# A change to a kernel

A Trainium2 kernel in raw Bass. Each change is traced through the code before it is run; then its result is given, and at the end why.

## The inputs

From the reference program:

~~~python
kernel_name = 'mk_decoder_postln_d1_seqx_r4_3c7790'
~~~

The reference program's inputs, by name, type and shape:

~~~text
x: float32 [4, 1024, 256]
ctx_768: float32 [4, 77, 192]
mask_BxS_bk0: bool [4, 1024]
L0_attn_Wqkv: float32 [768, 256]
L0_attn_Wout: float32 [256, 256]
L0_attn_Wpos: float32 [16, 4]
L0_attn_coeffs: float32 [4, 101]
L0_xattn_Wq: float32 [256, 256]
L0_xattn_Wkv: float32 [512, 192]
L0_ffn_Wg: float32 [8, 256]
L0_ffn_W1: float32 [8, 512, 256]
L0_ffn_b1: float32 [8, 512]
L0_ffn_A1: float32 [8, 16, 256]
L0_ffn_B1: float32 [8, 512, 16]
L0_ffn_W2: float32 [8, 256, 512]
L0_ffn_b2: float32 [8, 256]
L0_ffn_A2: float32 [8, 16, 512]
L0_ffn_B2: float32 [8, 256, 16]
L0_ffn_W3: float32 [8, 512, 256]
L0_ffn_b3: float32 [8, 512]
L0_ffn_A3: float32 [8, 16, 256]
L0_ffn_B3: float32 [8, 512, 16]
~~~

## The kernel

This version passes the check below. Parts that the changes do not touch are left out, as marked.

~~~python
import math
from contextlib import ExitStack
import numpy as np
import concourse.bass as bass
from concourse import mybir
F32 = mybir.dt.float32
BF16 = mybir.dt.bfloat16
I32 = mybir.dt.int32
U8 = mybir.dt.uint8
ALU = mybir.AluOpType
ACT = mybir.ActivationFunctionType
AXX = mybir.AxisListType.X
RMAX = bass.bass_isa.ReduceOp.max
P = 128
B, S, D = 4, 1024, 256
T = B * S
# ... lines 17 to 22 left out
CH = 512
NCH = T // CH
# ... lines 25 to 34 left out
TT = CH // P
NTT = T // P
E_, HID, R = 8, 512, 16
EPS = 1e-5
# ... lines 39 to 42 left out
        def sb(name, shape, dt=F32):
            return ctx.enter_context(nc.sbuf_tensor("pt_" + name, shape, dt))
        def sem(name):
            return ctx.enter_context(nc.semaphore("pt_" + name))
# ... lines 47 to 57 left out
        loaded, mm, copied, stored, exp_done = (sem(n) for n in ("loaded", "mm", "copied", "stored", "exp_done"))
        block = ctx.enter_context(nc.Block())
        @block.sync
        def _(sp):
            sp.dma_start(coeffs[:, :], io["coeffs"]).then_inc(loaded, 16)
            sp.dma_start(wpos[:, :], io["wposT"]).then_inc(loaded, 16)
            sp.dma_start(ramp[:, :], io["ramp"]).then_inc(loaded, 16)
            sp.dma_start(onehot[:, :], io["onehot"]).then_inc(loaded, 16)
            sp.wait_ge(copied, 4)
            sp.dma_start(io["line"], line[:, :]).then_inc(stored, 16)
            sp.wait_ge(exp_done, 1)
            sp.dma_start(io["factor_line"], factor[:, :]).then_inc(stored, 16)
            sp.wait_ge(stored, 32)
        @block.tensor
        def _(pe):
            pe.wait_ge(loaded, 64)
            nc.tensor.matmul(ps_small[:TAPS, 0, :H], coeffs[:, :], wpos[:, :], start=True, stop=True).then_inc(mm, 1)
            pe.wait_ge(copied, 1)
            nc.tensor.matmul(ps_small[:RES, 1, :H], ramp[:, :], combined[:, :], start=True, stop=True).then_inc(mm, 1)
            pe.wait_ge(copied, 2)
            for n in range(4):
                last = nc.tensor.matmul(ps_line[:, n, :], table[:, :], onehot[:, n * 512:(n + 1) * 512],
                                        start=True, stop=True)
            last.then_inc(mm, 1)
        @block.vector
        def _(dve):
            dve.wait_ge(mm, 1)
            nc.vector.tensor_copy(combined[:, :], ps_small[:TAPS, 0, :H]).then_inc(copied, 1)
            dve.wait_ge(mm, 2)
            nc.vector.tensor_copy(table[:, :], ps_small[:RES, 1, :H]).then_inc(copied, 1)
            dve.wait_ge(mm, 3)
            flat = ps_line[:, :, :].rearrange("h a b -> h (a b)")
            nc.vector.reduce_max(peak[:, :], flat[:, 0:2 * S - 1], AXX).then_inc(copied, 1)
            dve.wait_ge(copied, 3)
            nc.vector.tensor_scalar(line[:, :], flat, peak[:, 0:1], 4.0, ALU.subtract, ALU.mult).then_inc(copied, 1)
        @block.scalar
        def _(act):
            load_cross_constants(act, io, cc, cs)
            act.wait_ge(copied, 4)
            nc.scalar.activation(factor[:, :], line[:, :], ACT.Exp, scale=0.25).then_inc(exp_done, 1)
# ... lines 98 to 105 left out
        def sb(name, shape, dt=F32):
            return ctx.enter_context(nc.sbuf_tensor("qp_" + name, shape, dt))
        def sem(name):
            return ctx.enter_context(nc.semaphore("qp_" + name))
# ... lines 110 to 132 left out
        block = ctx.enter_context(nc.Block())
# ... lines 134 to 261 left out
        def _(pool):
            def low_parts(c):
                for u in range(4):
                    pool.wait_ge(mid_done, 4 * c + u + 1)
                    nc.gpsimd.tensor_tensor(parts[u][:, 2, :], rest[u][:, :], parts[u][:, 1, :],
                                            ALU.subtract).then_inc(lo_done, 1)
            with pool.Fori(0, NCH) as c:
                low_parts(c)
            pool.wait_ge(kmax_steps, 2)
            nc.gpsimd.partition_all_reduce(k_max[:, 1:2], k_max[:, 0:1], P, RMAX).then_inc(kmax_steps, 1)
            cross_setup_pool(nc, pool, cs)
# ... lines 273 to 280 left out
def self_attention(nc, io, cc):
    with ExitStack() as ctx:
        def sb(name, shape, dt=F32):
            return ctx.enter_context(nc.sbuf_tensor("sa_" + name, shape, dt))
        def sem(name):
            return ctx.enter_context(nc.semaphore("sa_" + name))
        RING, LAG = 4, 3
# ... lines 288 to 300 left out
        loaded = [sem(f"loaded{i}") for i in range(2)]
        strips_loaded = [sem(f"strips_loaded{i}") for i in range(2)]
        factors_loaded = [sem(f"factors_loaded{i}") for i in range(2)]
        sum_scores, factor_scores, added, exp_done, factor_exp, weighted, pv_done = (
            sem(n) for n in ("sum_scores", "factor_scores", "added", "exp_done", "factor_exp", "weighted", "pv_done"))
        o_copied = sem("o_copied")
        o_stored = [sem(f"o_stored{i}") for i in range(2)]
        block = ctx.enter_context(nc.Block())
# ... lines 309 to 313 left out
        def _(sp):
            def load(m):
                hg, b, i = m // B, m % B, m % 2
                if m >= 2:
                    sp.wait_ge(pv_done, STEPS * (m - 1))
                sp.dma_start(q[i][0:ROWS, :, :], rows_of(io["qstack"], hg, b, 0, ROWS)).then_inc(loaded[i], 16)
                sp.dma_start(q[i][ROWS:ROWS + 1, :, :], rows_of(io["qstack"], hg, b, ROWS, 1)).then_inc(loaded[i], 16)
                sp.dma_start(k[i][0:ROWS, :, :], rows_of(io["kstack"], hg, b, 0, ROWS)).then_inc(loaded[i], 16)
                sp.dma_start(v[i][:, :, :], vsrc[b, hg]).then_inc(loaded[i], 16)
# ... lines 323 to 354 left out
        def _(pe):
# ... lines 356 to 392 left out
        def _(dve):
# ... lines 394 to 427 left out
        def _(act):
            def exp_of_scores(s):
# ... lines 430 to 432 left out
                nc.scalar.activation(probs[s % RING][:, 2:4, :], ps_factor[:, :, :], ACT.Exp,
                                     scale=0.25).then_inc(factor_exp, 1)
            def exp_of_sums(s):
                heads = 2 if is_factor(s, 1) else HPG
                act.wait_ge(added, sums_before(s, 0) + heads // 2)
                nc.scalar.activation(probs[s % RING][:, 0:heads, :], probs[s % RING][:, 0:heads, :], ACT.Exp,
                                     scale=0.25).then_inc(exp_done, 1)
# ... lines 440 to 445 left out
        def _(pool):
            for s in range(NSTEP):
                hg, ih, jt = s // (B * STEPS), (s // JT) % IH, s % JT
                c1 = STRIP - (ih * CH + (JT - 1 - jt) * P)
                if s % (B * STEPS) == 0:
                    pool.wait_ge(factors_loaded[hg % 2], 16 * (hg // 2 + 1))
                if is_factor(s, 1):
                    pool.wait_ge(factor_exp, factors_before(s) + 1)
                    nc.gpsimd.tensor_tensor(probs[s % RING][:, 2:4, :], probs[s % RING][:, 2:4, :],
                                            factors[hg % 2][:, :, c1 - CH:c1][:, :, ::-1], ALU.mult).then_inc(weighted, 1)
class CrossSpace:
    def __init__(self, arena):
        self.arena, self.used = arena, 0
# ... lines 459 to 467 left out
def cross_constants(nc, ctx):
    arena = ctx.enter_context(nc.sbuf_tensor("arena", [P, ARENA], F32))
    space = CrossSpace(arena)
    cc = {
# ... lines 472 to 478 left out
        "w_loaded": ctx.enter_context(nc.semaphore("cross_w_loaded")),
        "den_loaded": ctx.enter_context(nc.semaphore("den_loaded")),
        "rec_done": ctx.enter_context(nc.semaphore("rec_done")),
        "rec_stored": ctx.enter_context(nc.semaphore("rec_stored")),
        "oc0_loaded": ctx.enter_context(nc.semaphore("oc0_loaded")),
        "x10_loaded": ctx.enter_context(nc.semaphore("x10_loaded")),
    }
    return cc
def cross_setup_space(nc, ctx):
    def sb(name, shape, dt=F32):
        return ctx.enter_context(nc.sbuf_tensor("cs_" + name, shape, dt))
# ... lines 490 to 492 left out
        "parity": sb("parity", [P, 2]), "same16": sb("same16", [P, P]), "mask8": sb("mask8", [P, NTT], U8),
# ... lines 494 to 503 left out
    for dst, name in ((cs["ctx_a"], "ctxT_a"), (cs["ctx_b"], "ctxT_b"), (cs["wkv_a"], "wkvT_a"),
                      (cs["wkv_b"], "wkvT_b"), (cs["parity"], "parity"), (cs["same16"], "same16"),
                      (cs["mask8"], "mask"), (cc["ident"], "ident"),
                      (cc["block8"], "block8")):
        act.dma_start(dst[:, :], io[name]).then_inc(cc["w_loaded"], 16)
    for dst, name in ((cc["wout"], "woutT"), (cc["wq"], "wqT"), (cc["wg"], "wgT")):
# ... lines 510 to 589 left out
def moments_of(dve, nc, stats_done, stats_count, stats, moments, halves_done, before, done):
    gap = moments[:, :, 2]
    spread = moments[:, :, 3]
# ... lines 593 to 602 left out
PAIRS = H // 2
# ... lines 604 to 606 left out
def cross_block(nc, io, cc, x2_all, logits):
    with ExitStack() as ctx:
        def sb(name, shape, dt=F32):
            return ctx.enter_context(nc.sbuf_tensor("cb_" + name, shape, dt))
        def sem(name):
            return ctx.enter_context(nc.semaphore("cb_" + name))
        wout, wq, wg, ident, ones, mask = (cc[n] for n in ("wout", "wq", "wg", "ident", "ones", "mask"))
# ... lines 614 to 625 left out
        stats = [sb(f"stats{i}", [P, TT, 6]) for i in range(2)]
        moments = [sb(f"moments{i}", [P, TT, 4]) for i in range(2)]
        rstd = [sb(f"rstd{i}", [P, TT]) for i in range(2)]
        rstd_masked = [sb(f"rstd_masked{i}", [P, TT]) for i in range(2)]
        exponent = sb("exponent", [P, TT])
        eps = sb("eps", [P, TT])
# ... lines 632 to 648 left out
        dve_done, var_done, rstd_done, rstd_masked_done = (
            sem(n) for n in ("dve_done", "var_done", "rstd_done", "rstd_masked_done"))
        var2_done, rstd2_done, normed2, verdict, counted = (
            sem(n) for n in ("var2_done", "rstd2_done", "normed2", "verdict", "counted"))
        block = ctx.enter_context(nc.Block())
        @block.sync
        def _(sp):
# ... lines 656 to 669 left out
        def _(pe):
# ... lines 671 to 696 left out
            def logits_of(n, j):
# ... lines 698 to 703 left out
                for h in range(2):
                    rows = slice(32 * (2 * i + h), 32 * (2 * i + h) + 32)
# ... lines 706 to 708 left out
            def outputs(n, g):
# ... lines 710 to 713 left out
                for h in range(HPG):
                    head = HPG * g + h
# ... lines 716 to 737 left out
            def gate(n):
                pe.wait_ge(post_drained, POST * n + GATE)
                for t in range(TT):
                    for k in range(KT):
                        last = nc.tensor.matmul(ps_post[:, t * E_:(t + 1) * E_], x2T[:, k, t * P:(t + 1) * P],
                                                wg[:, k, :], start=(k == 0), stop=(k == KT - 1))
                last.then_inc(post_filled, 1)
# ... lines 745 to 780 left out
        def _(act):
            def exponentials(n, j):
                k, a, i = pair_heads(j)
                use, head = PAIRS * n + j, 8 * k + 4 * i + a
# ... lines 785 to 787 left out
                nc.scalar.activation(pT[:, head:head + 3:2, :], ps_l[use % 2][:NK, :, :], ACT.Exp,
                                     bias=neg_shift[:NK, 0:1], scale=HD ** -0.5).then_inc(exp_done, 1)
# ... lines 790 to 824 left out
        def _(dve):
            done = [0]
            def counted_step(instruction):
                done[0] += 1
                instruction.then_inc(dve_done, 1)
                return done[0]
            nc.vector.memset(exponent[:, :], -0.5)
            nc.vector.memset(eps[:, :], EPS).then_inc(set_up, 1)
            def moments_of_tiles(last, stats, moments, done_at):
                gap, spread = moments[:, :, 2], moments[:, :, 3]
                dve.wait_ge(dve_done, last)
                gap_at = counted_step(nc.vector.tensor_tensor(gap, stats[:, :, 1], stats[:, :, 4], ALU.subtract))
                counted_step(nc.vector.tensor_tensor(moments[:, :, 0:2], stats[:, :, 1:3], stats[:, :, 4:6], ALU.add))
                dve.wait_ge(dve_done, gap_at)
                spread_at = counted_step(nc.vector.scalar_tensor_tensor(out=spread, in0=gap, scalar=0.25, in1=gap,
# ... lines 840 to 903 left out
            for n in range(NCH):
                if n >= 1:
                    divide(n - 1)
                    summed = add_x1(n - 1)
# ... lines 908 to 925 left out
            summed = add_x1(NCH - 1)
# ... lines 927 to 939 left out
        def _(pool):
            def scale(n):
# ... lines 942 to 975 left out
def exact_attention(nc, io, cc, x2_all, logits):
    with ExitStack() as ctx:
        def sb(name, shape, dt=F32):
            return ctx.enter_context(nc.sbuf_tensor("ex_" + name, shape, dt))
        def sem(name):
            return ctx.enter_context(nc.semaphore("ex_" + name))
        flag = cc["flag"]
        wout, wq, wg, mask, k_pad, v_all = (cc[n] for n in ("wout", "wq", "wg", "mask", "k_pad", "v_all"))
        ident = cc["ident"]
# ... lines 985 to 1016 left out
        stats = sb("stats", [P, TT, 6])
        moments = sb("moments", [P, TT, 4])
        root = sb("root", [P, TT])
        rstd = sb("rstd", [P, TT])
# ... lines 1021 to 1039 left out
        block = ctx.enter_context(nc.Block())
# ... lines 1041 to 1044 left out
        def _(sp):
# ... lines 1046 to 1076 left out
        def _(pe):
# ... lines 1078 to 1174 left out
        def _(dve):
            needed = dve.value_load(flag[0:1, 0:1], min_val=0, max_val=1)
            with dve.If(needed > 0):
# ... lines 1178 to 1219 left out
                with dve.Fori(0, B) as b:
                    for c in range(2):
                        n = 2 * b + c
                        done = [0]
                        def step(instruction):
                            done[0] += 1
                            instruction.then_inc(chunk_steps, 1)
                            dve.wait_ge(chunk_steps, STEPS_PER_CHUNK * n + done[0])
                        def normalise(src, dst, moment):
# ... lines 1229 to 1292 left out
        def _(act):
            needed = act.value_load(flag[0:1, 0:1], min_val=0, max_val=1)
            with act.If(needed > 0):
# ... lines 1296 to 1305 left out
                with act.Fori(0, NCH) as n:
                    act.wait_ge(dve_phase, DVE_PHASES * n + VAR[0])
                    nc.scalar.activation(root[:, :], moments[:, :, 1], ACT.Sqrt).then_inc(act_phase, 1)
                    act.wait_ge(pe_phase, PE_PHASES * n + X1_TURNED)
                    nc.scalar.activation(xT[:, 0, :], ps_o[0][:, :], ACT.Copy)
                    nc.scalar.activation(xT[:, 1, :], ps_o[1][:, :], ACT.Copy).then_inc(act_phase, 1)
                    act.wait_ge(pe_phase, PE_PHASES * n + Q_READY)
                    nc.scalar.activation(qT[:, :, :], ps_s[1][:, :, :], ACT.Copy, scale=HD ** -0.5).then_inc(act_phase, 1)
# ... lines 1314 to 1327 left out
                    nc.scalar.activation(root[:, :], moments[:, :, 1], ACT.Sqrt).then_inc(act_phase, 1)
                    act.wait_ge(pe_phase, PE_PHASES * n + X2_TURNED)
                    nc.scalar.activation(x2T[:, 0, :], ps_o[0][:, :], ACT.Copy)
                    nc.scalar.activation(x2T[:, 1, :], ps_o[1][:, :], ACT.Copy).then_inc(act_phase, 1)
# ... lines 1332 to 1338 stand in the diff
        def sem(name):
            return ctx.enter_context(nc.semaphore("ro_" + name))
        tri = sb("tri", [P, P])
        ones = sb("ones", [P, P])
# ... lines 1343 to 1349 stand in the diff
        slot_hot = [space.take(P, PIECE, NT) for i in range(2)]
        place_i = sb("place_i", [P, 2, 2, NTT], I32)
        slot, lane = sb("slot", [P, 2, NTT]), sb("lane", [P, 2, NTT])
        factors = [space.take(P, FAC) for i in range(2)]
# ... lines 1354 to 1358 left out
        place = sb("place", [P, 2, NTT])
        passed = sb("passed", [1, NT, E_])
        owner = sb("owner", [1, NT])
        ps_c = [ctx.enter_context(nc.psum_tensor(f"ro_c{i}", [P, NTT, E_], F32)) for i in range(2)]
        ps_m = [ctx.enter_context(nc.psum_tensor(f"ro_m{i}", [P, HID], F32)) for i in range(6)]
        const_loaded, w_loaded, bias_loaded = sem("const_loaded"), sem("w_loaded"), sem("bias_loaded")
        factors_loaded = [sem(f"factors_loaded{i}") for i in range(2)]
        chosen, counted, exp_done, steps = sem("chosen"), sem("counted"), sem("exp_done"), sem("steps")
        difference, hot, reversed_, x2_stored = sem("difference"), sem("hot"), sem("reversed"), sem("x2_stored")
        valued = sem("valued")
        low_rank, merged, cleared = sem("low_rank"), sem("merged"), sem("cleared")
        block = ctx.enter_context(nc.Block())
# ... lines 1371 to 1377 stand in the diff
                sp.dma_start(factors[i][0:R, :], io["factors"][i]).then_inc(factors_loaded[i], 16)
            sp.dma_start(io["x2_rows"].rearrange("(t p) d -> p t d", p=P), x2_all[:, :, :]).then_inc(x2_stored, 16)
            for dst, name in ((w1, "w1T"), (w3, "w3T"), (w2, "w2T")):
                sp.dma_start(dst[:, :, :, :], io[name].rearrange("e (k p) n -> p e k n", p=P)).then_inc(w_loaded, 16)
            sp.dma_start(b13[:, :, :, :].rearrange("p e a h -> p (e a h)"),
                         bass.AP(io["b13"].tensor, 0, [[0, P], [1, E_ * 2 * HID]])).then_inc(bias_loaded, 16)
            sp.dma_start(ident[:, :], io["ident"]).then_inc(bias_loaded, 16)
            with sp.Fori(0, E_ // 2 - 1) as pair:
                for i in range(2):
                    sp.wait_ge(low_rank, 6 * (2 * pair + i) + 6)
                    sp.dma_start(factors[i][0:R, :], io["factors"][2 * pair + i + 2]).then_inc(factors_loaded[i], 16)
            sp.wait_ge(bias_loaded, 32)
            sp.wait_ge(x2_stored, 16)
# ... lines 1391 to 1397 stand in the diff
            into = ps_c[0][:, :, :].rearrange("p t e -> p (t e)")[:, 0:NT]
            for piece in range(2 * NTT // PIECE):
                pe.wait_ge(hot, piece + 1)
                pe.wait_ge(valued, piece + 1)
# ... lines 1402 to 1405 left out
            with pe.Fori(0, E_ // 2) as pair:
                for i in range(2):
                    pe.wait_ge(factors_loaded[i], 16 * pair + 16)
                    f = factors[i]
                    for n in range(6):
                        pe.wait_ge(merged, 6 * (2 * pair + i) + n + 1)
# ... lines 1412 to 1422 left out
        def _(act):
            act.wait_ge(difference, 1)
            nc.scalar.activation(e2[:, :], top2[:, :], ACT.Exp).then_inc(exp_done, 1)
        @block.vector
        def _(dve):
            done = [0]
            def step(instruction):
                done[0] += 1
                instruction.then_inc(steps, 1)
                dve.wait_ge(steps, done[0])
            def over_experts(a):
                return a.unsqueeze(2).to_broadcast([P, NTT, E_])
            def over_tiles(a):
                return a.unsqueeze(1).to_broadcast([P, NTT, E_])
            def pick(values, top, onehot):
                step(nc.vector.tensor_reduce(top, values, AXX, ALU.max))
                step(nc.vector.tensor_tensor(equal[:, :, :], values, over_experts(top), ALU.is_equal))
# ... lines 1440 to 1446 stand in the diff
            pick(rest[:, :, :], top2[:, :], second[:, :, :])
            nc.vector.tensor_tensor(equal[:, :, :], first[:, :, :], second[:, :, :], ALU.add).then_inc(chosen, 1)
            nc.vector.tensor_tensor(top2[:, :], top2[:, :], top1[:, :], ALU.subtract).then_inc(difference, 1)
# ... lines 1450 to 1455 left out
            src, dst = total, run
            for shift in (1, 2, 4, 8, 16):
                nc.vector.tensor_copy(dst[:, 0:shift, :], src[:, 0:shift, :])
                step(nc.vector.tensor_tensor(dst[:, shift:, :], src[:, shift:, :], src[:, :NTT - shift, :], ALU.add))
                src, dst = dst, (run2 if dst is run else run)
# ... lines 1461 to 1470 left out
            step(nc.vector.tensor_scalar(b[:, :], b[:, :], float(P), None, ALU.mult))
            step(nc.vector.tensor_tensor(key[:, :, :], src[:, :, :], total[:, :, :], ALU.subtract))
            step(nc.vector.tensor_tensor(key[:, :, :], ps_c[0][:, :, :], key[:, :, :], ALU.add))
            step(nc.vector.tensor_tensor(key[:, :, :], key[:, :, :], over_tiles(b[:, :]), ALU.add))
# ... lines 1475 to 1481 stand in the diff
            step(nc.vector.scalar_tensor_tensor(out=lane[:, :, :], in0=slot[:, :, :], scalar=-float(P),
                                                in1=place[:, :, :], op0=ALU.mult, op1=ALU.add))
            for piece in range(2 * NTT // PIECE):
                n, cut, i = piece // 8, slice(piece % 8 * PIECE, (piece % 8 + 1) * PIECE), piece % 2
                if piece >= 2:
                    dve.wait_ge(reversed_, piece - 1)
# ... lines 1488 to 1493 left out
            step(nc.vector.tensor_tensor(passed[:, :, :], slots[0:1, :].unsqueeze(2).to_broadcast([1, NT, E_]),
                                         last_tile[0:1, :].unsqueeze(1).to_broadcast([1, NT, E_]), ALU.is_ge))
            step(nc.vector.tensor_reduce(owner[:, :], passed[:, :, :], AXX, ALU.add))
# ... lines 1497 to 1504 stand in the diff
                    target = (w1, w3, w2)[n // 2]
                    if n < 4:
                        into = target[:, e, n % 2, :]
                    else:
                        into = target[:, e, 2 * (n - 4):2 * (n - 4) + 2, :].rearrange("p a d -> p (a d)")
                    dve.wait_ge(low_rank, 6 * e + n + 1)
                    nc.vector.tensor_tensor(into, ps_m[n][:, :], into, ALU.add).then_inc(merged, 1)
        @block.gpsimd
# ... lines 1513 to 1526 stand in the diff
        def sem(name):
            return ctx.enter_context(nc.semaphore("xp_" + name))
        KH = HID // P
        b2 = sb("b2", [P, E_, D])
        b2_loaded = sem("b2_loaded")
# ... lines 1532 to 1543 left out
        y_stored = [sem(f"y_stored{i}") for i in range(2)]
        (x_turned, x_copied, h_ready, biased, silu_done, g_done, g_turned, g_copied, y_ready, y_done) = (
            sem(n) for n in ("x_turned", "x_copied", "h_ready", "biased", "silu_done", "g_done", "g_turned",
                             "g_copied", "y_ready", "y_done"))
        block = ctx.enter_context(nc.Block())
        LOOPED = NT - 4
        def pipeline(eng, head, body, tail):
            head()
            with eng.Fori(0, LOOPED // 2) as pair:
                for i in range(2):
                    body(2 * pair + 1 + i, 1 + i)
            tail()
        @block.sync
# ... lines 1557 to 1580 stand in the diff
            def turn_x(s, parity, pair):
                pe.wait_ge(x_loaded[parity % 2], 16 * pair + 16)
                pe.wait_ge(x_copied, s)
# ... lines 1584 to 1600 left out
            def out(s, parity):
                e = pe.value_load(tile_expert[0:1, bass.ds(s, 1)], min_val=0, max_val=E_ - 1)
                pe.wait_ge(g_copied, s + 1)
                pe.wait_ge(y_done, 1 + s)
                for k in range(KH):
                    last = nc.tensor.matmul(ps_y[:, 0:D], gT[parity % 2][:, k, :], w2[:, e, k, :],
                                            start=(k == 0), stop=(k == KH - 1))
                last.then_inc(y_ready, 1)
            def head():
                turn_x(0, 0, 0)
                hidden(0, 0)
                turn_x(1, 1, 0)
                hidden(1, 1)
                turn_x(2, 0, 1)
                turn_g(0, 0)
            def body(s, parity):
                hidden(s + 1, parity + 1)
                turn_x(s + 2, parity, pair_of(s, parity))
                turn_g(s, parity)
                out(s - 1, parity - 1)
            def pair_of(s, parity):
                return s // 2 + 1
            def tail():
                for s in range(NT - 3, NT):
                    if s + 1 < NT:
                        hidden(s + 1, s + 1)
                    if s + 2 < NT:
                        turn_x(s + 2, s, (s + 2) // 2)
                    turn_g(s, s)
                    out(s - 1, s - 1)
                out(NT - 1, NT - 1)
            pipeline(pe, head, body, tail)
        @block.scalar
        def _(act):
            def copy_x(s, parity):
                act.wait_ge(x_turned, s + 1)
                nc.scalar.activation(xT[parity % 2][:, :, :], ps_x[:, :, :], ACT.Copy).then_inc(x_copied, 1)
            def copy_g(s, parity):
                act.wait_ge(g_turned, s + 1)
                nc.scalar.activation(gT[parity % 2][:, :, :], ps_g[:, :, :], ACT.Copy).then_inc(g_copied, 1)
            def silu(s, parity):
                act.wait_ge(biased, s + 1)
                nc.scalar.activation(h[parity % 2][:, 0, :], h[parity % 2][:, 0, :], ACT.Silu).then_inc(silu_done, 1)
            def head():
                copy_x(0, 0)
                copy_x(1, 1)
                silu(0, 0)
                copy_x(2, 0)
                copy_g(0, 0)
                silu(1, 1)
            def body(s, parity):
                copy_x(s + 2, parity)
                copy_g(s, parity)
                silu(s + 1, parity + 1)
            def tail():
                for s in range(NT - 3, NT):
                    if s + 2 < NT:
                        copy_x(s + 2, s)
                    copy_g(s, s)
                    if s + 1 < NT:
                        silu(s + 1, s + 1)
# ... lines 1662 to 1784 stand in the diff
    scratch("line", [H, 2 * S])
    scratch("factor_line", [H, 2 * S])
    scratch("qstack", [2, (ROWS + 1) * 8, T], BF16)
    scratch("kstack", [2, (ROWS + 1) * 8, T], BF16)
    scratch("vpad", [T, H * 32])
    scratch("kmax", [P, 1])
# ... lines 1791 to 1797 stand in the diff
        with ExitStack() as early:
            cs = cross_setup_space(nc, early)
            position_tables(nc, io, cc, cs)
            project_qkv(nc, io, cc, cs)
        self_attention(nc, io, cc)
        def sb(name, shape, dt=F32):
            return outer.enter_context(nc.sbuf_tensor(name, shape, dt))
        x2_all = sb("x2_all", [P, NTT, D])
        logits = sb("logits", [P, NTT, E_])
# ... lines 1807 to 1814 stand in the diff
            w3 = inner.enter_context(nc.sbuf_tensor("w3", [P, E_, KT, HID], F32))
# ... lines 1816 to 1825 stand in the diff
    proto = np.linspace(0.0, 1.0, RES).astype(np.float32)
    ramp = np.zeros((TAPS, RES), np.float32)
    for tap in range(TAPS):
        ramp[tap, tap:] = proto[:RES - tap]
    p = np.arange(P)
    return {
# ... lines 1832 to 1837 left out
        "members": (p[:, None] % 8 == np.arange(8)[None, :]).astype(mybir.dt.np(BF16)),
        "tri": (p[:, None] < p[None, :]).astype(np.float32),
        "all_ones": np.ones((P, P), np.float32),
# ... lines 1841 to 1847 stand in the diff
             L0_ffn_B2, L0_ffn_W3, L0_ffn_b3, L0_ffn_A3, L0_ffn_B3):
    def turned(w):
        return w.transpose(0, 2, 1)
# ... lines 1851 to 1870 left out
    arrays, io = {}, {}
    for name, a in {**laid_out(**{k: np.asarray(v) for k, v in inputs.items()}), **constants()}.items():
        arrays[name] = np.ascontiguousarray(a)
        io[name] = nc.dram_tensor(name, a.shape, mybir.dt.from_np(a.dtype), kind="ExternalInput").ap()
# ... lines 1875 to 1877 left out
~~~

## The check

Each version is built for the chip and then run in the instruction-level simulator with its race detector on. The run must end, and the outputs must be finite and agree with the reference within bounds. A version can fail by a data race, a semaphore race, a deadlock, NaN or inf, wrong values, a read of memory that it has not written, or a refusal by the build. The simulator fills memory that was never written with NaN and refuses most reads of bytes that still belong to an earlier tile. The race detector takes semaphore waits and drains, with what follows from them, as order. Queue order serves between TensorE's matmuls and transposes, except in the row-tile case below; on another engine it does not order a compute instruction's write after an earlier compute instruction's read, whatever the distance. It also counts as data races, when nothing orders them, two engines on one PSUM bank and 32-partition quadrant, reads included; two matmuls from different row tiles of one tiling mode into one bank and quadrant; and two Pool instructions in which different Q7 cores both read or both write the same 16 partitions, the cores being counted from each operand's start partition. A wait on an engine's compute instruction covers its earlier compute instructions. Most reads of SBUF or PSUM bytes last written under another tensor's name are refused, padding included.

## Change 1, to the kernel above

~~~diff
--- before.py
+++ after.py
@@ -1332,7 +1332,8 @@
 NT = T * 2 // P + E_
 FAC = 3 * D + 3 * HID
 U32 = mybir.dt.uint32
-def route_and_merge(nc, io, arena, x2_all, logits, weights, rows, token_of, tile_expert, w1, w3, w2, b13, ident):
+def route_and_merge(nc, io, arena, x2_all, logits, weights, token_of, place_of, tile_expert, w1, w3, w2, b13,
+                    ident):
     with ExitStack() as ctx:
         def sb(name, shape, dt=F32):
             return ctx.enter_context(nc.sbuf_tensor("ro_" + name, shape, dt))
@@ -1343,7 +1344,9 @@
         order = sb("order", [P, E_])
         slots = sb("slots", [P, NT])
         lanes = sb("lanes", [P, P])
-        tokens = sb("tokens", [P, NTT])
+        numbers = sb("numbers", [P, 2 * NTT])
+        dump = sb("dump", [P, NT])
+        found, second_choice, empty = (sb(n, [P, NT]) for n in ("found", "second_choice", "empty"))
         PIECE = NTT // 8
         space = CrossSpace(arena)
         lane_hot = [space.take(P, PIECE, P) for i in range(2)]
@@ -1371,7 +1374,7 @@
         @block.sync
         def _(sp):
             for dst, name in ((tri, "tri"), (ones, "all_ones"), (order, "order"), (slots, "slots"),
-                              (lanes, "lanes"), (tokens, "tokens")):
+                              (lanes, "lanes"), (numbers, "numbers"), (dump, "dump")):
                 sp.dma_start(dst[:, :], io[name]).then_inc(const_loaded, 16)
             for i in range(2):
                 sp.wait_ge(cleared, i + 1)
@@ -1391,7 +1394,7 @@
         @block.tensor
         def _(pe):
             pe.sem_inc(merged, 6)
-            pe.wait_ge(const_loaded, 96)
+            pe.wait_ge(const_loaded, 112)
             pe.wait_ge(chosen, 1)
             nc.tensor.matmul(ps_c[0][:, :, :], tri[:, :], equal[:, :, :], start=True, stop=True)
             nc.tensor.matmul(ps_c[1][:, :, :], ones[:, :], equal[:, :, :], start=True, stop=True).then_inc(counted, 1)
@@ -1440,7 +1443,7 @@
                 step(nc.vector.tensor_tensor(key[:, :, :], equal[:, :, :], over_tiles(order[:, :]), ALU.mult))
                 step(nc.vector.tensor_reduce(best[:, :], key[:, :, :], AXX, ALU.max))
                 step(nc.vector.tensor_tensor(onehot, key[:, :, :], over_experts(best[:, :]), ALU.is_equal))
-            dve.wait_ge(const_loaded, 96)
+            dve.wait_ge(const_loaded, 112)
             pick(logits[:, :, :], top1[:, :], first[:, :, :])
             step(nc.vector.scalar_tensor_tensor(out=rest[:, :, :], in0=first[:, :, :], scalar=-3e38,
                                                 in1=logits[:, :, :], op0=ALU.mult, op1=ALU.add))
@@ -1475,7 +1478,6 @@
             for n, onehot in enumerate((first, second)):
                 step(nc.vector.tensor_tensor(rest[:, :, :], key[:, :, :], onehot[:, :, :], ALU.mult))
                 step(nc.vector.tensor_reduce(place[:, n, :], rest[:, :, :], AXX, ALU.add))
-            step(nc.vector.tensor_copy(rows[:, :, :], place[:, :, :]))
             step(nc.vector.tensor_copy(place_i[:, 0, :, :], place[:, :, :]))
             step(nc.vector.tensor_scalar(place_i[:, 1, :, :], place_i[:, 0, :, :], 7, None, ALU.arith_shift_right))
             step(nc.vector.tensor_copy(slot[:, :, :], place_i[:, 1, :, :]))
@@ -1497,8 +1499,16 @@
             step(nc.vector.tensor_scalar(owner[:, :], owner[:, :], float(E_ - 1), None, ALU.min))
             step(nc.vector.tensor_copy(tile_expert[:, :], owner[:, :]))
             dve.wait_ge(reversed_, 2 * NTT // PIECE)
-            step(nc.vector.tensor_copy(token_of[:, :],
-                                       ps_c[0][:, :, :].rearrange("p t e -> p (t e)")[:, 0:NT]))
+            number = ps_c[0][:, :, :].rearrange("p t e -> p (t e)")[:, 0:NT]
+            step(nc.vector.tensor_scalar(second_choice[:, :], number, T + 0.5, -float(T), ALU.is_gt, ALU.mult))
+            step(nc.vector.scalar_tensor_tensor(out=found[:, :], in0=number, scalar=-1.0, in1=second_choice[:, :],
+                                                op0=ALU.add, op1=ALU.add))
+            step(nc.vector.tensor_scalar(token_of[:, :], found[:, :], 0.0, None, ALU.max))
+            step(nc.vector.scalar_tensor_tensor(out=empty[:, :], in0=number, scalar=0.5, in1=dump[:, :],
+                                                op0=ALU.is_lt, op1=ALU.mult))
+            step(nc.vector.scalar_tensor_tensor(out=found[:, :], in0=number, scalar=-1.0, in1=empty[:, :],
+                                                op0=ALU.add, op1=ALU.add))
+            step(nc.vector.tensor_copy(place_of[:, :], found[:, :]))
             dve.wait_ge(w_loaded, 48)
             with dve.Fori(0, E_) as e:
                 for n in range(6):
@@ -1513,14 +1523,14 @@
         def _(pool):
             for i in range(2):
                 nc.gpsimd.memset(factors[i][:, :], 0.0).then_inc(cleared, 1)
-            pool.wait_ge(const_loaded, 96)
+            pool.wait_ge(const_loaded, 112)
             for piece in range(2 * NTT // PIECE):
-                cut, i = slice(piece % 8 * PIECE, (piece % 8 + 1) * PIECE), piece % 2
+                cut, i = slice(piece * PIECE, (piece + 1) * PIECE), piece % 2
                 pool.wait_ge(hot, piece + 1)
                 nc.gpsimd.tensor_tensor(slot_hot[i][:, :, :], slot_hot[i][:, :, :],
-                                        tokens[:, cut].unsqueeze(2).to_broadcast([P, PIECE, NT]),
+                                        numbers[:, cut].unsqueeze(2).to_broadcast([P, PIECE, NT]),
                                         ALU.mult).then_inc(valued, 1)
-def experts(nc, io, arena, token_of, tile_expert, w1, w3, w2, b13, ident):
+def experts(nc, io, arena, token_of, place_of, tile_expert, w1, w3, w2, b13, ident):
     with ExitStack() as ctx:
         def sb(name, shape, dt=F32):
             return ctx.enter_context(nc.sbuf_tensor("xp_" + name, shape, dt))
@@ -1557,24 +1567,25 @@
         def _(sp):
             sp.dma_start(b2[:, :, :].rearrange("p e d -> p (e d)"),
                          bass.AP(io["b2"].tensor, 0, [[0, P], [1, E_ * D]])).then_inc(b2_loaded, 16)
-            def store(s, parity):
-                sp.wait_ge(y_done, 1 + s + 1)
-                sp.dma_start(io["table_y"][bass.ds(s * P, P), :], y[parity % 2][:, :]).then_inc(y_stored[parity % 2], 16)
-            with sp.Fori(0, (NT - 4) // 2) as pair:
-                for i in range(2):
-                    store(2 * pair + i, i)
-            for s in range(NT - 4, NT):
-                store(s, s)
             for i in range(2):
-                sp.wait_ge(y_stored[i], 1 + 16 * NT // 2)
+                sp.wait_ge(y_stored[i], 16 * NT // 2)
         @block.gpsimd
         def _(pool):
-            for s in range(NT):
+            def gather(s):
                 if s >= 2:
                     pool.wait_ge(x_turned, s - 1)
                 pool.indirect_dma_start(out=x[s % 2][:, :], out_offset=None, in_=io["x2_rows"],
                                         in_offset=bass.IndirectOffsetOnAxis(token_of[:, s:s + 1], 0)
                                         ).then_inc(x_loaded[s % 2], 16)
+            def scatter(s):
+                pool.wait_ge(y_done, 1 + s + 1)
+                pool.indirect_dma_start(out=io["y_places"], out_offset=bass.IndirectOffsetOnAxis(place_of[:, s:s + 1], 0),
+                                        in_=y[s % 2][:, :], in_offset=None).then_inc(y_stored[s % 2], 16)
+            for s in range(NT + 5):
+                if s < NT:
+                    gather(s)
+                if s >= 5:
+                    scatter(s - 5)
         @block.tensor
         def _(pe):
             pe.sem_inc(y_done, 1)
@@ -1662,123 +1673,136 @@
             pipeline(act, head, body, tail)
         @block.vector
         def _(dve):
-            for i in range(2):
-                dve.sem_inc(y_stored[i], 1)
-            def gate(s, parity):
-                i = parity % 2
-                e = dve.value_load(tile_expert[0:1, bass.ds(s, 1)], min_val=0, max_val=E_ - 1)
+            def gate(s):
+                i = s % 2
+                e = dve.value_load(tile_expert[0:1, s:s + 1], min_val=0, max_val=E_ - 1)
                 dve.wait_ge(h_ready, s + 1)
                 nc.vector.tensor_tensor(h[i][:, :, :], ps_h[i][:, :, :], b13[:, e, :, :], ALU.add).then_inc(biased, 1)
                 dve.wait_ge(silu_done, s + 1)
                 nc.vector.tensor_tensor(g[i][:, :], h[i][:, 0, :], h[i][:, 1, :], ALU.mult).then_inc(g_done, 1)
-            def out(s, parity):
-                i = parity % 2
-                e = dve.value_load(tile_expert[0:1, bass.ds(s, 1)], min_val=0, max_val=E_ - 1)
+            def out(s):
+                i = s % 2
+                e = dve.value_load(tile_expert[0:1, s:s + 1], min_val=0, max_val=E_ - 1)
                 dve.wait_ge(y_ready, s + 1)
-                dve.wait_ge(y_stored[i], 1 + stored_before(s, parity))
+                if s >= 2:
+                    dve.wait_ge(y_stored[i], 16 * (s // 2))
                 nc.vector.tensor_tensor(y[i][:, :], ps_y[:, 0:D], b2[:, e, :], ALU.add).then_inc(y_done, 1)
-            def stored_before(s, parity):
-                return 16 * (s // 2)
-            def head():
-                gate(0, 0)
-                gate(1, 1)
-                dve.wait_ge(b2_loaded, 16)
-            def body(s, parity):
-                gate(s + 1, parity + 1)
-                out(s - 1, parity - 1)
-            def tail():
-                for s in range(NT - 3, NT):
-                    if s + 1 < NT:
-                        gate(s + 1, s + 1)
-                    out(s - 1, s - 1)
-                out(NT - 1, NT - 1)
-            pipeline(dve, head, body, tail)
-def combine(nc, io, x2_all, weights, rows):
+            gate(0)
+            gate(1)
+            dve.wait_ge(b2_loaded, 16)
+            for s in range(1, NT):
+                if s + 1 < NT:
+                    gate(s + 1)
+                out(s - 1)
+            out(NT - 1)
+def combine(nc, io, x2_all, weights):
     with ExitStack() as ctx:
         def sb(name, shape, dt=F32):
             return ctx.enter_context(nc.sbuf_tensor("co_" + name, shape, dt))
         def sem(name):
             return ctx.enter_context(nc.semaphore("co_" + name))
-        ya = [sb(f"ya{i}", [P, TT, D]) for i in range(2)]
-        yb = [sb(f"yb{i}", [P, TT, D]) for i in range(2)]
+        RING = 4
+        ya = [sb(f"ya{i}", [P, TT, D]) for i in range(RING)]
+        yb = [sb(f"yb{i}", [P, TT, D]) for i in range(RING)]
         out = [sb(f"out{i}", [P, TT, D]) for i in range(2)]
         stats = [sb(f"stats{i}", [P, TT, 6]) for i in range(2)]
         moments = [sb(f"moments{i}", [P, TT, 4]) for i in range(2)]
         rstd = [sb(f"rstd{i}", [P, TT]) for i in range(2)]
+        offset = [sb(f"offset{i}", [P, TT]) for i in range(2)]
         exponent = sb("exponent", [P, TT])
         eps = sb("eps", [P, TT])
-        gathered = [sem(f"gathered{i}") for i in range(2)]
-        exponent_set, halves_done, partial, summed, stat_done, var_done, rstd_done, normed = (
-            sem(n) for n in ("exponent_set", "halves_done", "partial", "summed", "stat_done", "var_done", "rstd_done", "normed"))
+        loaded = [sem(f"loaded{i}") for i in range(RING)]
+        exponent_set, weighted, summed, dve_done, var_done, rstd_done, offset_done, normed = (
+            sem(n) for n in ("exponent_set", "weighted", "summed", "dve_done", "var_done", "rstd_done", "offset_done",
+                             "normed"))
         stored = [sem(f"stored{i}") for i in range(2)]
         block = ctx.enter_context(nc.Block())
+        @block.sync
+        def _(sp):
+            def load(c):
+                for n, dst in enumerate((ya, yb)):
+                    rows = io["y_places"][n * T + c * CH:n * T + (c + 1) * CH, :]
+                    sp.dma_start(dst[c % RING][:, :, :], rows.rearrange("(t p) d -> p t d", p=P)
+                                 ).then_inc(loaded[c % RING], 16)
+            for c in range(RING):
+                load(c)
+            for c in range(NCH):
+                if c + RING < NCH:
+                    sp.wait_ge(summed, c + 1)
+                    load(c + RING)
+                sp.wait_ge(normed, c + 1)
+                sp.dma_start(io["out"][c * CH:(c + 1) * CH, :].rearrange("(t p) d -> p t d", p=P),
+                             out[c % 2][:, :, :]).then_inc(stored[c % 2], 16)
+            for i in range(2):
+                sp.wait_ge(stored[i], 16 * NCH // 2)
+        @block.scalar
+        def _(act):
+            def weight(c):
+                act.wait_ge(loaded[c % RING], 32 * (c // RING + 1))
+                for n, y in enumerate((ya, yb)):
+                    for t in range(TT):
+                        last = nc.scalar.activation(y[c % RING][:, t, :], y[c % RING][:, t, :], ACT.Copy,
+                                                    scale=weights[:, n, c * TT + t:c * TT + t + 1])
+                last.then_inc(weighted, 1)
+            def normalise(c):
+                act.wait_ge(offset_done, c + 1)
+                for t in range(TT):
+                    last = nc.scalar.activation(out[c % 2][:, t, :], out[c % 2][:, t, :], ACT.Identity,
+                                                bias=offset[c % 2][:, t:t + 1], scale=rstd[c % 2][:, t:t + 1])
+                last.then_inc(normed, 1)
+            weight(0)
+            for c in range(NCH):
+                if c + 1 < NCH:
+                    weight(c + 1)
+                normalise(c)
+        @block.vector
+        def _(dve):
+            done = [0]
+            def counted_step(instruction):
+                done[0] += 1
+                instruction.then_inc(dve_done, 1)
+                return done[0]
+            nc.vector.memset(exponent[:, :], -0.5)
+            nc.vector.memset(eps[:, :], EPS).then_inc(exponent_set, 1)
+            for c in range(NCH):
+                i = c % 2
+                dve.wait_ge(weighted, c + 1)
+                added = counted_step(nc.vector.tensor_tensor(ya[c % RING][:, :, :], ya[c % RING][:, :, :],
+                                                             yb[c % RING][:, :, :], ALU.add))
+                if c >= 2:
+                    dve.wait_ge(stored[i], 16 * (c // 2))
+                dve.wait_ge(dve_done, added)
+                nc.vector.tensor_tensor(out[i][:, :, :], ya[c % RING][:, :, :], x2_all[:, c * TT:(c + 1) * TT, :],
+                                        ALU.add).then_inc(summed, 1)
+                dve.wait_ge(summed, c + 1)
+                for t in range(TT):
+                    last = counted_step(nc.vector.bn_stats(stats[i][:, t, :], out[i][:, t, :]))
+                gap, spread = moments[i][:, :, 2], moments[i][:, :, 3]
+                dve.wait_ge(dve_done, last)
+                gap_at = counted_step(nc.vector.tensor_tensor(gap, stats[i][:, :, 1], stats[i][:, :, 4], ALU.subtract))
+                counted_step(nc.vector.tensor_tensor(moments[i][:, :, 0:2], stats[i][:, :, 1:3], stats[i][:, :, 4:6],
+                                                     ALU.add))
+                dve.wait_ge(dve_done, gap_at)
+                spread_at = counted_step(nc.vector.scalar_tensor_tensor(out=spread, in0=gap, scalar=0.25, in1=gap,
+                                                                        op0=ALU.mult, op1=ALU.mult))
+                dve.wait_ge(dve_done, spread_at)
+                nc.vector.tensor_scalar(moments[i][:, :, 0], moments[i][:, :, 0], -0.5, None, ALU.mult)
+                nc.vector.scalar_tensor_tensor(out=moments[i][:, :, 1], in0=moments[i][:, :, 1], scalar=1.0 / D,
+                                               in1=spread, op0=ALU.mult, op1=ALU.add).then_inc(var_done, 1)
         @block.gpsimd
         def _(pool):
-            def gather(c):
+            pool.wait_ge(exponent_set, 1)
+            for c in range(NCH):
+                i = c % 2
+                pool.wait_ge(var_done, c + 1)
                 if c >= 2:
-                    pool.wait_ge(summed, TT * (c - 1))
-                for t in range(TT):
-                    for n, dst in enumerate((ya, yb)):
-                        pool.indirect_dma_start(
-                            out=dst[c % 2][:, t, :], out_offset=None, in_=io["table_y"],
-                            in_offset=bass.IndirectOffsetOnAxis(rows[:, n, c * TT + t:c * TT + t + 1], 0)
-                        ).then_inc(gathered[c % 2], 16)
-            gather(0)
-            for c in range(NCH):
-                if c + 1 < NCH:
-                    gather(c + 1)
-                pool.wait_ge(var_done, c + 1)
-                nc.gpsimd.tensor_tensor(rstd[c % 2][:, :], moments[c % 2][:, :, 1], eps[:, :], ALU.add).then_inc(rstd_done, 1)
-                if c == 0:
-                    pool.wait_ge(exponent_set, 2)
+                    pool.wait_ge(normed, c - 1)
+                nc.gpsimd.tensor_tensor(rstd[i][:, :], moments[i][:, :, 1], eps[:, :], ALU.add).then_inc(rstd_done, 1)
                 pool.wait_ge(rstd_done, 2 * c + 1)
-                nc.gpsimd.tensor_tensor(rstd[c % 2][:, :], rstd[c % 2][:, :], exponent[:, :], ALU.pow).then_inc(rstd_done, 1)
-        @block.vector
-        def _(dve):
-            for i in range(2):
-                dve.sem_inc(stored[i], 1)
-            nc.vector.memset(exponent[:, :], -0.5).then_inc(exponent_set, 1)
-            nc.vector.memset(eps[:, :], EPS).then_inc(exponent_set, 1)
-            def add_up(pair, i):
-                c = 2 * pair + i
-                dve.wait_ge(gathered[i], 16 * 2 * TT * (pair + 1))
-                for t in range(TT):
-                    n = c * TT + t
-                    nc.vector.scalar_tensor_tensor(out=ya[i][:, t, :], in0=ya[i][:, t, :],
-                                                   scalar=weights[:, 0, bass.ds(n, 1)], in1=x2_all[:, n, :],
-                                                   op0=ALU.mult, op1=ALU.add).then_inc(partial, 1)
-                for t in range(TT):
-                    n = c * TT + t
-                    dve.wait_ge(partial, n + 1)
-                    if t == 0:
-                        dve.wait_ge(stored[i], 1 + 16 * pair)
-                    nc.vector.scalar_tensor_tensor(out=out[i][:, t, :], in0=yb[i][:, t, :],
-                                                   scalar=weights[:, 1, bass.ds(n, 1)], in1=ya[i][:, t, :],
-                                                   op0=ALU.mult, op1=ALU.add).then_inc(summed, 1)
-                for t in range(TT):
-                    dve.wait_ge(summed, c * TT + t + 1)
-                    nc.vector.bn_stats(stats[i][:, t, :], out[i][:, t, :]).then_inc(stat_done, 1)
-                moments_of(dve, nc, stat_done, c * TT + TT, stats[i], moments[i], halves_done, 4 * c, var_done)
-            def normalise(pair, i):
-                c = 2 * pair + i
-                dve.wait_ge(rstd_done, 2 * c + 2)
-                for t in range(TT):
-                    nc.vector.tensor_scalar(out[i][:, t, :], out[i][:, t, :], moments[i][:, t, 0:1],
-                                            rstd[i][:, t:t + 1], ALU.subtract, ALU.mult).then_inc(normed, 1)
-            with dve.Fori(0, NCH // 2) as pair:
-                for i in range(2):
-                    add_up(pair, i)
-                    normalise(pair, i)
-        @block.sync
-        def _(sp):
-            with sp.Fori(0, NCH // 2) as pair:
-                for i in range(2):
-                    c = 2 * pair + i
-                    sp.wait_ge(normed, TT * (c + 1))
-                    sp.dma_start(io["out"][bass.ds(c * CH, CH), :].rearrange("(t p) d -> p t d", p=P),
-                                 out[i][:, :, :]).then_inc(stored[i], 16)
-            for i in range(2):
-                sp.wait_ge(stored[i], 1 + 16 * NCH // 2)
+                nc.gpsimd.tensor_tensor(rstd[i][:, :], rstd[i][:, :], exponent[:, :], ALU.pow).then_inc(rstd_done, 1)
+                pool.wait_ge(rstd_done, 2 * c + 2)
+                nc.gpsimd.tensor_tensor(offset[i][:, :], moments[i][:, :, 0], rstd[i][:, :],
+                                        ALU.mult).then_inc(offset_done, 1)
 def decoder_layer(nc, io):
     def scratch(name, shape, dt=F32):
         io[name] = nc.dram_tensor(name, shape, dt).ap()
@@ -1791,7 +1815,7 @@
     scratch("oT", [HG, P, T])
     scratch("rec", [H, T])
     scratch("x2_rows", [T, D])
-    scratch("table_y", [NT * P, D])
+    scratch("y_places", [2 * T + 2 * P, D])
     io["out"] = io["out"].rearrange("b s d -> (b s) d")
     with ExitStack() as outer:
         cc = cross_constants(nc, outer)
@@ -1807,8 +1831,8 @@
         cross_block(nc, io, cc, x2_all, logits)
         exact_attention(nc, io, cc, x2_all, logits)
         weights = sb("weights", [P, 2, NTT])
-        rows = sb("rows", [P, 2, NTT], U32)
         token_of = sb("token_of", [P, NT], U32)
+        place_of = sb("place_of", [P, NT], U32)
         tile_expert = sb("tile_expert", [1, NT], I32)
         with ExitStack() as inner:
             w1 = inner.enter_context(nc.sbuf_tensor("w1", [P, E_, KT, HID], F32))
@@ -1816,10 +1840,10 @@
             w2 = inner.enter_context(nc.sbuf_tensor("w2", [P, E_, HID // P, D], F32))
             b13 = inner.enter_context(nc.sbuf_tensor("ffn_b13", [P, E_, 2, HID], F32))
             ident = inner.enter_context(nc.sbuf_tensor("ffn_ident", [P, P], F32))
-            route_and_merge(nc, io, cc["arena"], x2_all, logits, weights, rows, token_of, tile_expert, w1, w3, w2,
-                            b13, ident)
-            experts(nc, io, cc["arena"], token_of, tile_expert, w1, w3, w2, b13, ident)
-        combine(nc, io, x2_all, weights, rows)
+            route_and_merge(nc, io, cc["arena"], x2_all, logits, weights, token_of, place_of, tile_expert,
+                            w1, w3, w2, b13, ident)
+            experts(nc, io, cc["arena"], token_of, place_of, tile_expert, w1, w3, w2, b13, ident)
+        combine(nc, io, x2_all, weights)
 def constants():
     dist = np.abs(np.arange(2 * S) - (S - 1)).astype(np.float32)
     index = np.clip(np.round(dist / np.float32(S - 1) * np.float32(RES - 1)).astype(np.int32), 0, RES - 1)
@@ -1841,7 +1865,8 @@
         "order": np.tile(np.arange(E_, 0, -1, dtype=np.float32), (P, 1)),
         "slots": np.tile(np.arange(NT, dtype=np.float32), (P, 1)),
         "lanes": np.tile(np.arange(P, dtype=np.float32), (P, 1)),
-        "tokens": np.arange(T, dtype=np.float32).reshape(NTT, P).T,
+        "numbers": np.arange(1, 2 * T + 1, dtype=np.float32).reshape(2 * NTT, P).T,
+        "dump": (2 * T + P * (np.arange(NT)[None, :] % 2) + p[:, None] + 1).astype(np.float32),
     }
 def laid_out(x, ctx_768, mask_BxS_bk0, L0_attn_Wqkv, L0_attn_Wout, L0_attn_Wpos, L0_attn_coeffs, L0_xattn_Wq,
              L0_xattn_Wkv, L0_ffn_Wg, L0_ffn_W1, L0_ffn_b1, L0_ffn_A1, L0_ffn_B1, L0_ffn_W2, L0_ffn_b2, L0_ffn_A2,
~~~

### Trace

1. Hunks in the diff's order.
- `route_and_merge`: loses `rows`, gains `place_of`.
- `tokens` becomes `numbers` [P, 64]. `dump`, `found`, `second_choice` and `empty`, each [P, 72], are added.
- Sync loads seven constants, and three waits on `const_loaded` go from 96 to 112.
- The copy into `rows` goes. The readout of `ps_c[0]` becomes six steps that make `token_of` and `place_of`.
- Pool multiplies by `numbers[:, cut]` with a full-range `cut`.
- `experts`: the Sync stores become Pool scatters into `y_places`. The Vector loop is unrolled, and the `sem_inc` of `y_stored` goes.
- `combine` is rewritten over five engines with a ring of four.
- The scratch tensor, the calls and the constants follow.

2. Constants. Seven DMAs of 16 give 112, and the PE, Vector and Pool waits printed all ask for 112. `numbers` and `dump` are float32 arrays with the shapes of their tiles. T = 4096, NTT = 32, NT = 8192 // 128 + 8 = 72. `numbers[p, n*32 + t]` = 1 + n*4096 + 128t + p. PIECE is 4 and there are 16 pieces, so `cut` for piece 8 is columns 32 to 35, which is choice 1, tiles 0 to 3, matching `n = piece // 8`. Closed.

3. Are the decoded indices right? An occupied slot holds 1 + token for choice 0. `is_gt` against 4096.5 gives 0, and `found` = token. For choice 1 it holds 4097 + token, so `second_choice` = -4096 and `found` is again the token. An empty slot holds 0, `found` = -1, and the max makes it 0, a legal row. For places, an occupied slot gives number - 1, in 0 to 8191. An empty one gives -1 + dump = 8192 + 128*(s % 2) + p, at most 8447, inside the 8448 rows. All values are exact in fp32 before conversion to U32.

4. Operands and order of those six steps. Each Vector instruction has at most one PSUM tensor (`number`), as the Trainium skill's PSUM page requires, and starts at partition 0. Every instruction sits in `step`, which waits on `steps`, so the reuse of `found` after `token_of` has read it is ordered. `reversed_` at 16 precedes the first read. The later PE work printed targets `ps_m`, whose six full-bank tensors are apart from `ps_c`. Closed.

5. Space. Route grows by 128 + 4*288 = 1280 bytes, plus 32 for `place_of` against `rows`. `ARENA` and other sizes are left out, so the total cannot be formed. In `combine`, four more 4 KiB buffers and `offset` stand after `inner` has released three 32 KiB weights and `b13`, so that growth fits the released room.

6. Could Pool deadlock with the new order gather(s), scatter(s-5)? gather(5) waits `x_turned` 4, from `turn_x(3)` in PE body(1), ahead of `out(0)`. Then scatter(0) waits `y_done` 2, from Vector out(0), which waits for no scatter. gather(s) needs `turn_x(s-2)` in body(s-4). Before it PE runs out(s-6), which waits for Vector out(s-7), which waits for scatter(s-9). Pool has already issued up to scatter(s-6). For scatter(s-5), Vector out(s-5) needs scatter(s-7), also issued. At the tail, s = 72 to 76 issue scatters 67 to 71 only. No cycle.

7. Are scatters racing in DRAM? Occupied places are unique. Empty slots of s and s+1 use different dump blocks. Those of s and s+2 share one, but scatter(s+2) waits `y_done` s+4, whose Vector instruction waited `y_stored[i]` >= 16*((s+2)//2), so scatter(s) had landed. The same chain covers reuse of `y[i]` and leaves one DMA in flight per `y_stored` semaphore. For s = 2 the wait is 16, and for s = 70 it is 560. The last Sync wait is 576 = 36*16. `y_done` 2 needs PE's own increment, since Vector out cannot run before PE's matmul. Within one scatter no row repeats, which answers the DMA page's warning on duplicate indices.

8. Vector in `experts`. gate(0), gate(1), then gate(s+1), out(s-1), ending out(70), out(71): the old head, body and tail order. `h[i]` and `g[i]` reuse: `h_ready` for s comes after PE's `turn_g(s-2)` by PE program order, with the PE's wait on `g_done` in left-out lines. The unroll issues 144 `value_load` calls where the loop needed about a dozen. Whether registers are recycled is not printed, so this remains an unresolved build risk.

9. `combine` loads. `y_places` rows 0 to 8191 are all scattered, and Sync waits both `y_stored` before the block ends. Each `loaded[c % 4]` gets 32 per load, and ACT waits 32*(c//4 + 1). load(c+4) waits `summed` c+1, after both Vector reads of `ya` and `yb` and hence after ACT's writes. No mixed increments.

10. Circular wait here? ACT runs weight(0), weight(1), normalise(0), weight(2), and so on. weight(4) precedes normalise(3) and needs load(4), issued at Sync c = 0 before the `normed` 1 wait. Vector at c = 2 waits store(0), from normalise(0), which precedes weight(2). At c = 7 it waits `stored[1]` 48, stores 1, 3 and 5. Sync's last waits are 64 each, four stores each. Closed.

11. Vector arithmetic. `added` is waited before `ya` is reread, `summed` before `bn_stats`, `last` before gap and sums. `spread_at` is gap_at + 2, so its wait covers the sum written between. `moments` 0 becomes -0.5*(mean a + mean b) = -mean, and 1 becomes M2/D + gap²/4. The final two instructions touch different columns, and `var_done` on the second covers the first.

12. Buffer reuse across c and c+2. `out[i]` waits the store. That store follows `normed`, `offset_done`, Pool's reads of `moments`, and `var_done`, so Vector's rewrites of `stats` and `moments` are ordered after their reads too. Pool's rewrite of `rstd[i]` and `offset[i]` waits `normed` c-1, which is ACT's read at c-2. Pool's three steps wait on `rstd_done` 2c+1 and 2c+2, and all start at partition 0 in SBUF. `exponent_set` on `eps` covers the earlier memset.

13. ACT operands. `weights[:, n, k:k+1]`, `rstd` and `offset` slices are [P, 1] SBUF pointers, a form the Trainium skill's ScalarE page gives for scale and bias. `Identity` yields out*rstd - mean*rstd, the same normalisation as the removed subtract and multiply. Each t is a separate slice, and the last increment covers the four or eight before it.

14. Weighing. No ordering, counting or index fault appears. What remains is unseen: registers for the unrolled loads and 1.3 KiB in route. The riskiest new access is the dump rows shared by scatters s and s+2, closed by `dve.wait_ge(y_stored[i], 16 * (s // 2))`. The forecast is a pass.

Verdict before the run: it passes the check (chance of passing: 79 in 100).

### Result

The version passed the check. It also gave the right result on a Trainium2 chip.

## Why change 1 passed

A near version failed with a semaphore race:

~~~text
SemaphoreRace: SP (I-15228) increments semaphore 249:co_stored from 16 to 32 and is not ordered after DVE (I-15403)'s wait for it >= 16, which can be met by SP (I-15223) (incremented it to 16) and also by this update: on hardware the wait may pass after either.
~~~

From that version to this one:

~~~diff
--- before.py
+++ after.py
@@ -1713,7 +1713,8 @@
         eps = sb("eps", [P, TT])
         loaded = [sem(f"loaded{i}") for i in range(RING)]
-        exponent_set, weighted, summed, dve_done, var_done, rstd_done, offset_done, normed, stored = (
+        exponent_set, weighted, summed, dve_done, var_done, rstd_done, offset_done, normed = (
             sem(n) for n in ("exponent_set", "weighted", "summed", "dve_done", "var_done", "rstd_done", "offset_done",
-                             "normed", "stored"))
+                             "normed"))
+        stored = [sem(f"stored{i}") for i in range(2)]
         block = ctx.enter_context(nc.Block())
         @block.sync
@@ -1732,6 +1733,7 @@
                 sp.wait_ge(normed, c + 1)
                 sp.dma_start(io["out"][c * CH:(c + 1) * CH, :].rearrange("(t p) d -> p t d", p=P),
-                             out[c % 2][:, :, :]).then_inc(stored, 16)
-            sp.wait_ge(stored, 16 * NCH)
+                             out[c % 2][:, :, :]).then_inc(stored[c % 2], 16)
+            for i in range(2):
+                sp.wait_ge(stored[i], 16 * NCH // 2)
         @block.scalar
         def _(act):
@@ -1769,5 +1771,5 @@
                                                              yb[c % RING][:, :, :], ALU.add))
                 if c >= 2:
-                    dve.wait_ge(stored, 16 * (c - 1))
+                    dve.wait_ge(stored[i], 16 * (c // 2))
                 dve.wait_ge(dve_done, added)
                 nc.vector.tensor_tensor(out[i][:, :, :], ya[c % RING][:, :, :], x2_all[:, c * TT:(c + 1) * TT, :],
~~~

The easiest place to break is Vector's reuse of `out[i]`: it must know that store(c-2) has landed while store(c-1) may still be in flight.

The near version kept one `stored` and waited for `16 * (c - 1)`. At c = 2 that is 16. Sync issues store(1) after `sp.wait_ge(normed, c + 1)`, and nothing puts that behind Vector's wait or behind the landing of store(0). So `stored` can rise from 16 to 32 around it, as the message says; I-15223 and I-15228 are likely stores 0 and 1, which it does not name by chunk.

The deciding rule is in the message and in the Trainium skill's DMA page: two DMAs in flight on one semaphore can fill each other's count, since up to 16 engines finish separately, so where the semaphore is waited on part-way, each in-flight slot needs its own semaphore.

Here `stored[c % 2]` and `dve.wait_ge(stored[i], 16 * (c // 2))` hold. The next increment of `stored[0]` comes from store(2), which needs `normed` 3. That follows `offset_done` 3, `var_done` 3 and `summed` 3, all after Vector's own wait for 16. One store is in flight per semaphore, so 16 can only mean that store(0) landed. The same chain gives 32 at c = 4 and 48 at c = 7.

The trace in hindsight. The forecast was right. Steps 10 and 12 decided it for `combine`: step 10 attributes `stored[1]` 48 to "stores 1, 3 and 5", and step 12 has `out[i]` wait for its store. Neither states that store(c) on the same semaphore cannot start before Vector's wait in chunk c has passed; step 7 made that argument only for `y_stored`, and step 14 ranked the dump rows as riskiest. One detail fails: step 1 says that `combine` is rewritten over five engines, but its new block uses four, Sync, Scalar, Vector and Pool, and no TensorE. Steps 5 and 8 left SBUF space and the 144 unrolled `value_load` calls open; the build and the chip run settle both. Step 7 leaned on left-out routing lines for unique places, and step 8 on a left-out `g_done` wait.

To carry over. When a store ring with two DMAs in flight is waited on part-way, check that each slot has its own semaphore and that the slot's next DMA cannot be issued before either the earlier wait has passed or the DMAs that it counts have landed.
